# A change to a kernel

A Trainium2 kernel in Tile for eight cores. Each change is traced through the code before it is run; then its result is given, and at the end why.

## The kernel

This version passes the check below. Parts that the changes do not touch are left out, as marked.

~~~python
import math
import ml_dtypes
import numpy as np
import concourse.bass as bass
from concourse import mybir
F32 = mybir.dt.float32
BF = mybir.dt.bfloat16
I32 = mybir.dt.int32
U8 = mybir.dt.uint8
I16 = mybir.dt.int16
F16 = mybir.dt.float16
AF = mybir.ActivationFunctionType
OP = mybir.AluOpType
AX = mybir.AxisListType
PSUM = bass.MemoryType.PSUM
DRAM = bass.MemoryType.DRAM
ALL = ("core_a", "core_b", "hbm")
GROUPS = [list(range(8))]
S = 512
D = 128
NH = 16
NE = 6
CAP = 128
EPS0 = 1e-4
RP = 96
STAND = 44.0
BITS = 24
def input_shard_spec():
    return {
        "L0_attn_X": (ALL, None, None),
        "L0_ffn_W1": (ALL, None, None, None),
        "L0_ffn_b1": (ALL, None, None),
        "L0_ffn_W2": (ALL, None, None, None),
        "L0_ffn_b2": (ALL, None, None),
    }
def _bf(a):
    return np.asarray(a, np.float32).astype(ml_dtypes.bfloat16)
def _tables():
    p = np.arange(128)
    t = {}
    t["ident"] = _bf(np.eye(128))
    t["identf"] = np.eye(128, dtype=np.float32)
    perm = np.zeros((128, 128), np.float32)
    for k in range(64):
        perm[2 * k + 1, 2 * k] = 1.0
        perm[2 * k, 2 * k + 1] = -1.0
    t["perm"] = _bf(perm)
    w = np.exp(np.arange(0, D, 2) * (-math.log(10000.0) / D))
    wf = np.repeat(w, 2)
    a = np.arange(S) + 1
    t["cosT"] = np.cos(wf[:, None] * a[None]).astype(np.float32)
    t["sinT"] = np.sin(wf[:, None] * a[None]).astype(np.float32)
    jj = np.arange(2 * S)
    pe = np.zeros((D, 2 * S))
    pe[0::2] = np.sin(w[:, None] * jj)
    pe[1::2] = np.cos(w[:, None] * jj)
    bs = np.zeros((RP, D))
    bs[:64, :64] = np.eye(64)
    bs[64:, 64:] = np.linalg.svd(pe[64:], full_matrices=False)[0][:, : RP - 64].T
    t["bsT"] = _bf(bs.T)
    pc = bs @ pe
    t["peU"], t["peL"] = _bf(pc[:, :S]), _bf(pc[:, S:])
    t["maskUT"] = np.repeat((p[:, None] >= p[None, :] + 1)[:, None, :], 2, 1).astype(np.uint8)
    t["maskUN"] = (p[None, :] >= p[:, None] + 1).astype(np.uint8)
    t["diagneg"] = _bf(-30000.0 * np.eye(128))
    hm = (p[:, None] // 8 == np.arange(16)[None, :]).astype(np.float32)
    t["hmask"] = hm
    t["hblk"] = _bf(hm)
    sel = np.zeros((16, 16, 128), np.float32)
    for h in range(16):
        sel[h, h] = 1.0
    t["selh"] = _bf(sel)
    md = np.ones((128, 4, 16), np.float32)
    md[127, 3] = 0.0
    t["maskD"] = md
    q = np.arange(96)
    half, r, e = q // 48, (q % 48) // 6, q % 6
    order = r * 2 + half
    t["eblk"] = _bf(e[:, None] == e[None, :])
    t["etri"] = _bf((e[:, None] == e[None, :]) & (order[:, None] < order[None, :]))
    em = (e[:, None] == np.arange(6)[None, :]).astype(np.float32)
    t["emask"] = em
    t["ecb"] = _bf(em * (order * 256.0)[:, None])
    t["pow2"] = np.repeat((0.5 ** np.arange(1, BITS + 2))[None], 96, 0).astype(np.float32)
    t["iota_s"] = np.repeat(np.arange(128, dtype=np.float32)[None], 96, 0)
    t["iota_p"] = p.astype(np.float32)[:, None]
    t["iota_t"] = np.repeat(np.arange(512, dtype=np.int16)[None], 128, 0)
    sq = np.zeros((128, 2, 8, 32), np.float32)
    for pp in range(8):
        for hl in range(2):
            rows = slice(64 * hl, 64 * hl + 64)
            sq[rows, 0, pp, 2 * pp + hl] = 0.25
            sq[rows, 1, pp, 16 + 2 * pp + hl] = 1.0
    t["selsq"] = _bf(sq)
    t["ones2"] = np.ones((2, 8, 512), ml_dtypes.bfloat16)
    t["offs"] = np.repeat((512.0 * np.arange(8))[:, None], 128, 1).astype(np.float32)
    return t
def kernel(tc, ins, outs):
    nc = tc.nc
    out = outs[0]
    V, A, G, T, SY = nc.vector, nc.scalar, nc.gpsimd, nc.tensor, nc.sync
# ... lines 102 to 105 left out
    with es:
# ... lines 107 to 111 left out
        dram = es.enter_context(tc.tile_pool(name="drm", bufs=1, space=DRAM))
        def pbig(dt=F32):
            return big.tile([128, 1024], dt, name="pbig", tag="pbig")
        def pacc():
            return acc.tile([128, 512], F32, name="pacc", tag="pacc")
        def pout():
            return outp.tile([128, 512], F32, name="po", tag="po")
        def pmm(dt=F32):
            return mm.tile([128, 512], dt, name="pmm", tag="pmm")
        def ctile(shape, dt, name):
            return cst.tile(shape, dt, name=name)
        X = ctile([128, 4, 128], BF, "X")
        SY.dma_start(out=X[:], in_=ins["L0_attn_X"][:, :, :].rearrange("o (c p) d -> p (o c) d", p=128))
        Win = ctile([128, NH, 4, 64], BF, "Win")
        wv = ins["L0_attn_W_in"][:, :].rearrange("d (h k e) -> d h k e", h=NH, k=4)
        for i in range(4):
            (SY if i % 2 else A).dma_start(out=Win[:, 4 * i : 4 * i + 4], in_=wv[:, 4 * i : 4 * i + 4])
        binr = ctile([128, 2, NH, 64], BF, "binr")
        V.memset(binr[:], 0.0)
        e0 = ctile([128, 128], BF, "e0")
        V.memset(e0[:], 0.0)
        V.memset(e0[0:1, :], 1.0)
        bqr = ctile([8, 2, 2, 64], BF, "bqr")
        bi = ins["L0_attn_b_in"][:]
        for i in range(2):
            SY.dma_start(out=bqr[:, i], in_=bi.rearrange("(p s k e) -> k p s e", s=2, k=4, e=64)[i])
            SY.dma_start(out=binr[0:1, i], in_=bi.rearrange("(o h k e) -> k o h e", o=1, h=NH, k=4)[2 + i])
        def tab(name, eng=SY):
            h = tabs[name]
            t = ctile(list(h.shape), h.dtype, "t_" + name)
            eng.dma_start(out=t[:], in_=h[:])
            return t
        ident = tab("ident")
        selsq = tab("selsq")
        onesb = ctile([128, 512], BF, "onesb")
# ... lines 147 to 154 left out
        def layernorm(src, dst, pool, nm):
            st = pool.tile([128, 4, 6], F32, name=nm + "st")
            mv = pool.tile([128, 4, 2], F32, name=nm + "mv")
# ... lines 158 to 161 left out
            sd = pool.tile([128, 4], F32, name=nm + "sd")
            A.activation(out=sd[:], in_=mv[:, :, 1], func=AF.Sqrt, bias=cbias[:, 2:3])
            rs = pool.tile([128, 4], F32, name=nm + "rs")
# ... lines 165 to 168 left out
        dh = dram.tile([3, 32, 2, 512], BF, name="dh")
        with tc.sbuf_pool(name="l0", bufs=1) as l0, tc.sbuf_pool(name="l0w", bufs=2) as l0w, tc.sbuf_pool(name="l0g", bufs=10) as l0g, tc.sbuf_pool(name="l0l", bufs=6) as l0l, tc.manual_schedule():
            QA = l0.tile([128, 8, 2, 512], BF, name="QA")
            KA = l0.tile([128, 8, 2, 512], BF, name="KA")
# ... lines 173 to 177 left out
            XT = l0.tile([128, 512], BF, name="XT")
# ... lines 179 to 185 left out
            bqc = l0.tile([128, 2, 8], F32, name="bqc")
            V.tensor_scalar(out=bqc[:, 0], in0=ps[:, 0:8], scalar1=-2.0, scalar2=None, op0=OP.mult)
            V.tensor_copy(bqc[:, 1], ps[:, 8:16])
            Wqk = l0.tile([128, 2, NH, 64], BF, name="Wqk")
# ... lines 190 to 192 left out
            QP = l0.tile([128, 8, 512], BF, name="QP")
            KP = l0.tile([128, 8, 512], BF, name="KP")
            VA = l0.tile([128, 4, NH, 65], BF, name="VA")
            G.memset(VA[:, :, :, 64:65], 1.0)
            GT = l0.tile([128, 4, NH, 64], BF, name="GT")
            HT = l0.tile([128, 8, 512], BF, name="HT")
            sqs = {}
            def proj_qk(pp):
                for k, dst in ((0, QP), (1, KP)):
                    ps = pmm()
                    T.matmul(ps[:], lhsT=Wqk[:, k, 2 * pp : 2 * pp + 2, :].rearrange("p h e -> p (h e)"), rhs=XT[:], start=True, stop=True)
                    if k == 0:
                        A.activation(out=dst[:, pp, :], in_=ps[:], func=AF.Identity, bias=bqc[:, 0, pp : pp + 1], scale=-2.0)
                    else:
                        V.tensor_scalar(out=dst[:, pp, :], in0=ps[:], scalar1=bqc[:, 1, pp : pp + 1], scalar2=None, op0=OP.add)
            def squares(pp, eng):
                for k, src in ((0, QP), (1, KP)):
                    sqs[k, pp] = l0w.tile([128, 512], BF, name=f"sq{k}", bufs=3)
                    eng.tensor_tensor(out=sqs[k, pp][:], in0=src[:, pp, :], in1=src[:, pp, :], op=OP.mult)
            def move(pairs):
                p0, p1 = pairs[0], pairs[-1] + 1
                for src, dst in ((QP, QA), (KP, KA)):
                    SY.dma_start(out=dst[0:64, p0:p1, 0, :], in_=src[0:64, p0:p1, :])
                    SY.dma_start(out=dst[64:128, p0:p1, 1, :], in_=src[64:128, p0:p1, :])
            def norms(gi, pairs):
                pa = pacc()
                n = len(pairs)
                for pi, pp in enumerate(pairs):
                    for k in range(2):
                        T.matmul(pa[0:32, :], lhsT=selsq[:, k, pp, :], rhs=sqs[k, pp][:], start=(pi == 0 and k == 0), stop=(pi == n - 1 and k == 1))
                return pa
            def aux(gi, pairs, pa):
                p0, p1 = pairs[0], pairs[-1] + 1
                hl = l0w.tile([32, 2, 512], BF, name="hl")
                V.tensor_copy(hl[:, 0, :], pa[0:32, :])
                V.tensor_tensor(out=hl[:, 1, :], in0=pa[0:32, :], in1=hl[:, 0, :], op=OP.subtract)
                SY.dma_start(out=dh[gi], in_=hl[:])
                dv = dh[gi].rearrange("(k p s) a t -> k s a p t", k=2, s=2)
                for s_ in range(2):
                    for k, dst in ((0, QA), (1, KA)):
                        SY.dma_start(out=dst[64 * (1 - s_) + 2 * k : 64 * (1 - s_) + 2 * k + 2, p0:p1, s_, :], in_=dv[k, s_, :, p0:p1, :])
            def proj_vg(c, hh, k, dst, eng):
                ps = pmm()
                hs = slice(8 * hh, 8 * hh + 8)
                T.matmul(ps[:], lhsT=XT[:, 128 * c : 128 * c + 128], rhs=Win[:, hs, 2 + k, :], start=True, stop=False)
                T.matmul(ps[:], lhsT=e0[:], rhs=binr[:, k, hs, :], start=False, stop=True)
                src = ps[:].rearrange("p (h e) -> p h e", h=8)
                if eng is A:
                    A.copy(out=dst, in_=src)
                else:
                    V.tensor_copy(dst, src)
            gt, lt_ = {}, {}
            def distances(h):
                pp, s_ = h // 2, h % 2
                gt[h] = l0g.tile([128, 4, 512], BF, name="g")
                for c2 in range(2):
                    ps = pbig()
                    for ci in range(2):
                        c = 2 * c2 + ci
                        T.matmul(ps[:, 512 * ci : 512 * ci + 512], lhsT=KA[:, pp, s_, 128 * c : 128 * c + 128], rhs=QA[:, pp, s_, :], start=True, stop=True)
                    V.tensor_scalar(out=gt[h][:, 2 * c2 : 2 * c2 + 2, :], in0=ps[:].rearrange("p (c t) -> p c t", c=2), scalar1=0.0, scalar2=None, op0=OP.max)
            def logs(h):
                lt_[h] = l0l.tile([128, 4, 512], F16, name="L")
                A.activation(out=lt_[h][:], in_=gt[h][:], func=AF.Ln, bias=cbias[:, 0:1])
            def sigm(h):
                A.activation(out=gt[h][:], in_=lt_[h][:], func=AF.Sigmoid, bias=cbias[:, 1:2], scale=-0.5)
            hp = {}
            def square(h):
                rr = gt[h]
                (G if h in (2, 6, 10, 12) else V).tensor_tensor(out=rr[:], in0=rr[:], in1=rr[:], op=OP.mult)
            pvs = {}
            def average(h):
                pa = pacc()
                pv = pvs[h] = pa[:, 0:260].rearrange("p (c e) -> p c e", c=4)
                for tcx in range(4):
                    for c in range(4):
                        T.matmul(pv[:, tcx, :], lhsT=gt[h][:, c, 128 * tcx : 128 * tcx + 128], rhs=VA[:, c, h, :], start=(c == 0), stop=(c == 3))
            def normalise(h):
                pv = pvs[h]
                rec = l0w.tile([128, 4, 1], F32, name="rec")
                V.tensor_scalar(out=rec[:], in0=pv[:, :, 64:65], scalar1=EPS0**3, scalar2=None, op0=OP.add)
                V.reciprocal(out=rec[:], in_=rec[:])
                an = l0w.tile([128, 4, 64], BF, name="an")
                V.tensor_tensor(out=an[:], in0=pv[:, :, 0:64], in1=rec[:].to_broadcast([128, 4, 64]), op=OP.mult)
                k = h // 2
                if h % 2 == 0:
                    hp[k] = l0w.tile([128, 4, 2, 64], BF, name="Hp")
                (V if h == 15 else G).tensor_tensor(out=hp[k][:, :, h % 2, :], in0=an[:], in1=GT[:, :, h, :], op=OP.mult)
            def project(k):
                pt = pmm(BF)
                for tcx in range(4):
                    T.transpose(pt[:, 128 * tcx : 128 * tcx + 128], hp[k][:, tcx].rearrange("p a e -> p (a e)"), ident[:])
                V.tensor_copy(HT[:, k, :], pt[:])
                for c in range(4):
                    T.matmul(po[:, 128 * c : 128 * c + 128], lhsT=HT[:, k, 128 * c : 128 * c + 128], rhs=Wout[:, k, :], start=False, stop=(k == 7 and c == 3))
            batches = [list(range(0, 4)), list(range(4, 10)), list(range(10, 16))]
            g0, g1, g2 = [0, 1], [2, 3, 4], [5, 6, 7]
            def vproj(i):
                c, hh = i // 2, i % 2
                proj_vg(c, hh, 0, VA[:, c, 8 * hh : 8 * hh + 8, 0:64], A if hh == 0 else V)
            def gproj(i):
                c, hh = i // 2, i % 2
                proj_vg(c, hh, 1, GT[:, c, 8 * hh : 8 * hh + 8, :], A if hh == 0 else V)
# ... lines 296 to 303 left out
            aux(0, g0, pa)
            def row(name, n, eng=SY):
                t = ctile([1, n], BF, "r_" + name)
                eng.dma_start(out=t[:], in_=ins[name].flatten().rearrange("(o n) -> o n", o=1) if len(ins[name].shape) > 1 else ins[name][:].rearrange("(o n) -> o n", o=1))
                return t
            def mat(name, eng=SY):
                t = ctile([128, int(np.prod(ins[name].shape)) // 128], BF, "m_" + name)
                eng.dma_start(out=t[:], in_=ins[name][:, :])
                return t
            Wout = ctile([128, 8, 128], BF, "Wout")
            SY.dma_start(out=Wout[:], in_=ins["L0_attn_W_out"][:, :].rearrange("(k p) d -> p k d", p=128))
            bout = row("L0_attn_b_out", 128)
            for i in range(2, 8):
# ... lines 317 to 344 left out
            gproj(7)
            identf = tab("identf")
            Wr = ctile([48, 128], BF, "Wr")
            SY.dma_start(out=Wr[:], in_=ins["L0_ffn_Wr"][:, :])
            WrL = ctile([NE, 128], BF, "WrL")
            SY.dma_start(out=WrL[:], in_=ins["L0_ffn_Wr"][bass.ds(pid * NE, NE), :])
            offs = ctile([128, 1], F32, "offs")
            SY.dma_start(out=offs[:], in_=tabs["offs"][bass.ds(pid, 1), :].rearrange("o p -> p o"))
            eblk, etri, emask, ecb = tab("eblk"), tab("etri"), tab("emask"), tab("ecb")
            pow2, iota_s, iota_p, iota_t = tab("pow2"), tab("iota_s"), tab("iota_p"), tab("iota_t")
            perm, cosT, sinT, bsT = tab("perm"), tab("cosT"), tab("sinT"), tab("bsT")
            maskUT, maskUN, diagneg = tab("maskUT"), tab("maskUN"), tab("diagneg")
            hmask, hblk, selh, maskD = tab("hmask"), tab("hblk"), tab("selh"), tab("maskD")
            Wq, Wk, Wv, Wp, Wo = (mat("L1_attn_W" + c) for c in "qkvpo")
            gate, w0, w1 = mat("L1_ffn_gate_w"), mat("L1_ffn_w0"), mat("L1_ffn_w1")
            bv, bo = row("L1_attn_bv", 128), row("L1_attn_bo", 128)
            b01 = ctile([1, 256], BF, "b01")
            SY.dma_start(out=b01[:, 0:128], in_=ins["L1_ffn_b0"][:].rearrange("(o n) -> o n", o=1))
            SY.dma_start(out=b01[:, 128:256], in_=ins["L1_ffn_b1"][:].rearrange("(o n) -> o n", o=1))
            colb = ctile([128, 6], BF, "colb")
            for i, nm in enumerate(["ln_g", "ln_b", "bq", "bk"]):
                SY.dma_start(out=colb[:, i : i + 1], in_=ins["L1_attn_" + nm][:].rearrange("(p o) -> p o", o=1))
            for i, nm in enumerate(["u_bias", "v_bias"]):
                SY.dma_start(out=colb[:, 4 + i : 5 + i], in_=ins["L1_attn_" + nm][:, :].rearrange("h (d o) -> (h d) o", o=1))
            col = ctile([128, 6], F32, "col")
            bout4 = l0.tile([1, 4, 128], BF, name="bout4")
            V.tensor_copy(bout4[:], bout[:].unsqueeze(1).to_broadcast([1, 4, 128]))
            po = pout()
            T.matmul(po[:], lhsT=onesb[0:1, 0:128], rhs=bout4[:].rearrange("o c d -> o (c d)"), start=True, stop=False)
            pend = []
            def drain(n):
                while len(pend) > n:
                    h = pend.pop(0)
                    average(h)
                    normalise(h)
                    if h % 2 == 0 and h > 0:
                        project(h // 2 - 1)
            for b, hs in enumerate(batches):
                nxt = batches[b + 1] if b + 1 < len(batches) else []
                for i in range(max(len(hs), len(nxt))):
                    if i < len(hs):
                        sigm(hs[i])
                    if i < len(nxt):
                        distances(nxt[i])
                    if i < len(hs):
                        square(hs[i])
                        pend.append(hs[i])
                    drain(1)
                for h in nxt:
                    logs(h)
            drain(0)
            project(7)
            xs = l0.tile([128, 4, 128], F32, name="xs0")
# ... lines 398 to 400 left out
        zr = l1c.tile([128, NH, 514], BF, name="zr")
        LL = l1c.tile([128, 8, 512], BF, name="LL")
        LU = l1c.tile([128, 8, 512], BF, name="LU")
        WpM, WsM = l1c.tile([128, NH, 128], BF, name="WpM"), l1c.tile([128, NH, 128], BF, name="WsM")
        VB, VS = l1c.tile([128, 4, NH, 9], BF, name="VB"), l1c.tile([128, 4, NH, 9], BF, name="VS")
        w01T = l1c.tile([128, 256], BF, name="w01T")
        gatef = l1c.tile([128, 8], F32, name="gatef")
        wpt = l1c.tile([128, 2, 128], BF, name="wpt")
        dq = dram.tile([128, 512], BF, name="dq")
        dk = dram.tile([128, 512], BF, name="dk")
        V.tensor_copy(col[:], colb[:])
        x2 = ctile([128, 4, 128], F32, "x2")
        with tc.sbuf_pool(name="moe", bufs=1) as mo, tc.sbuf_pool(name="moew", bufs=2) as mw:
            def mt(shape, dt, nm):
                return mo.tile(shape, dt, name=nm)
            W1 = mt([128, NE, 4, 128], BF, "W1")
            for e in range(NE):
                G.dma_start(out=W1[:, e], in_=ins["L0_ffn_W1"][e, :, :, :].rearrange("s d m -> d s m"))
            W2 = mt([128, NE, 4, 32], BF, "W2")
            G.dma_start(out=W2[:], in_=ins["L0_ffn_W2"][:, :, :, :].rearrange("e s m k -> m (e s) k").rearrange("m (e s) k -> m e s k", e=NE))
            b1 = mt([1, NE, 4, 128], BF, "b1")
            SY.dma_start(out=b1[:], in_=ins["L0_ffn_b1"][:, :, :].rearrange("(o e) s m -> o e s m", o=1))
            b2 = mt([1, NE, 128], BF, "b2")
            SY.dma_start(out=b2[:], in_=ins["L0_ffn_b2"][:, :, :].rearrange("(o e) s k -> o e (s k)", o=1))
            x1b = mt([128, 4, 128], BF, "x1b")
            V.tensor_copy(x1b[:], x1[:])
            xtab = dram.tile([8, 4, 128, 128], BF, name="xtab")
            lg = mt([96, 256], F32, "lg")
            x1T = mt([128, 512], BF, "x1T")
            pt = pmm(BF)
            for c in range(4):
                T.transpose(pt[:, 128 * c : 128 * c + 128], x1b[:, c, :], ident[:])
            V.tensor_copy(x1T[:], pt[:])
            WrT = mt([128, 54], BF, "WrT")
            pt = pmm(BF)
            T.transpose(pt[:, 0:48], Wr[:], ident[0:48, 0:48])
            T.transpose(pt[:, 48:54], WrL[:], ident[0:NE, 0:NE])
            V.tensor_copy(WrT[:], pt[:, 0:54])
            pl = pmm()
            T.matmul(pl[0:48, :], lhsT=WrT[:, 0:48], rhs=x1T[:], start=True, stop=True)
            lgo = mt([48, 2, 256], F32, "lgo")
            V.tensor_copy(lgo[:], pl[0:48, :].rearrange("p (a b) -> p a b", a=2))
            with tc.collective(replica_groups=GROUPS, shared_outs=[lg[:], xtab[:]], sems=2) as cc:
                s0, s1 = cc.sems
                n = 0
                for hf in range(2):
                    n += cc.remote_dma_broadcast_einops(lg[48 * hf : 48 * hf + 48, :], lgo[:, hf, :], remote_sem=s0, rearrange="R (S e) t -> S (R e) t")
                n1 = cc.remote_dma_broadcast_einops(xtab[:, :, :, :].rearrange("r c p d -> r p c d"), x1b[:], remote_sem=s1, repeat="R p c d -> S R p c d")
                cc.wait_inc(s0, n, acquire=[lg[:]])
                cc.wait_inc(s1, n1, acquire=[xtab[:]])
            G.memset(zr[RP:128, :, :], 0.0)
            G.memset(zr[0:RP, :, 512:514], 0.0)
            for L, nm in ((LL, "peL"), (LU, "peU")):
                G.memset(L[RP:128, :, :], 0.0)
                SY.dma_start(out=L[0:RP], in_=tabs[nm][:, :].unsqueeze(1).to_broadcast([RP, 8, 512]))
            ps = pmm()
            T.matmul(ps[:, 0:128], lhsT=Wp[:], rhs=ident[:], start=True, stop=True)
            T.matmul(ps[:, 128:256], lhsT=Wp[:], rhs=perm[:], start=True, stop=True)
            V.tensor_copy(wpt[:], ps[:, 0:256].rearrange("p (a f) -> p a f", a=2))
            for i, wm in enumerate((WpM, WsM)):
                G.tensor_tensor(out=wm[:], in0=wpt[:, i : i + 1, :].to_broadcast([128, NH, 128]), in1=hmask[:].unsqueeze(2).to_broadcast([128, NH, 128]), op=OP.mult)
            G.memset(VB[:, :, :, 8:9], 1.0)
            G.memset(VS[:, :, :, 8:9], 1.0)
            pt = pmm(BF)
            T.transpose(pt[:, 0:128], w0[:], ident[:])
            T.transpose(pt[:, 128:256], w1[:], ident[:])
            V.tensor_copy(w01T[:], pt[:, 0:256])
            V.tensor_copy(gatef[:], gate[:])
            mx = mt([96, 2], F32, "mx")
            V.tensor_reduce(out=mx[:, 0:1], in_=lg[:], axis=AX.X, op=OP.max)
            V.tensor_reduce(out=mx[:, 1:2], in_=lg[:], axis=AX.X, op=OP.min, negate=True)
            pr = pmm()
            T.transpose(pr[0:1, 0:96], mx[:, 0:1], identf[0:96, 0:96])
            T.transpose(pr[0:1, 96:192], mx[:, 1:2], identf[0:96, 0:96])
            g6 = mt([1, 2, NE], F32, "g6")
            V.tensor_reduce(out=g6[:], in_=pr[0:1, 0:192].rearrange("p (a g e) -> p a e g", a=2, e=NE), axis=AX.X, op=OP.max)
            g96 = mt([1, 2, 16, NE], F32, "g96")
            for a in range(2):
                V.tensor_copy(g96[:, a], g6[:, a : a + 1, :].to_broadcast([1, 16, NE]))
            pr = pmm()
            T.matmul(pr[0:96, 0:1], lhsT=g96[:, 0].rearrange("p g e -> p (g e)"), rhs=onesf[0:1, 0:1], start=True, stop=True)
            T.matmul(pr[0:96, 1:2], lhsT=g96[:, 1].rearrange("p g e -> p (g e)"), rhs=onesf[0:1, 0:1], start=True, stop=True)
            T.matmul(pr[:, 8 : 8 + NE], lhsT=onesf[0:1, :], rhs=g6[:, 0, :], start=True, stop=True)
            nmax = mt([128, NE], F32, "nmax")
            V.tensor_scalar(out=nmax[:], in0=pr[:, 8 : 8 + NE], scalar1=-1.0, scalar2=None, op0=OP.mult)
            bnd = mt([96, 2], F32, "bnd")
            V.tensor_copy(bnd[:], pr[0:96, 0:2])
            width = mt([96, 1], F32, "width")
            V.tensor_tensor(out=width[:], in0=bnd[:, 0:1], in1=bnd[:, 1:2], op=OP.add)
            V.tensor_scalar(out=width[:], in0=width[:], scalar1=1.0001, scalar2=1e-6, op0=OP.mult, op1=OP.add)
            steps = mt([96, BITS + 1], F32, "steps")
            V.tensor_scalar(out=steps[:], in0=pow2[:], scalar1=width[:], scalar2=None, op0=OP.mult)
            lo = mt([96, 1], F32, "lo0")
            V.tensor_scalar(out=lo[:], in0=bnd[:, 1:2], scalar1=-1.00001, scalar2=None, op0=OP.mult)
            mid = mw.tile([96, 1], F32, name="mid")
            V.tensor_tensor(out=mid[:], in0=lo[:], in1=steps[:, 0:1], op=OP.add)
            junk = mt([128, 256], BF, "junk")
            for k in range(BITS):
                cnt = mw.tile([96, 1], BF, name="cnt")
                V.tensor_scalar(out=junk[0:96, :], in0=lg[:], scalar1=mid[:], scalar2=None, op0=OP.is_ge, op1=OP.add, accum_out=cnt[:])
                pc = pmm()
                T.matmul(pc[0:96, 0:1], lhsT=eblk[:], rhs=cnt[:], start=True, stop=True)
                u = mw.tile([96, 1], F32, name="u")
                V.tensor_scalar(out=u[:], in0=pc[0:96, 0:1], scalar1=CAP - 0.5, scalar2=steps[:, k : k + 1], op0=OP.is_ge, op1=OP.mult)
                mid2 = mw.tile([96, 1], F32, name="mid")
                V.scalar_tensor_tensor(out=mid2[:], in0=u[:], scalar=steps[:, k + 1 : k + 2], in1=mid[:], op0=OP.subtract, op1=OP.add)
                mid = mid2
            lo = mt([96, 1], F32, "lo")
            V.tensor_tensor(out=lo[:], in0=mid[:], in1=steps[:, BITS : BITS + 1], op=OP.subtract)
            hi = mt([96, 1], F32, "hi")
            V.tensor_tensor(out=hi[:], in0=mid[:], in1=steps[:, BITS : BITS + 1], op=OP.add)
            dm = mt([96, 256], BF, "dm")
            am = mt([96, 256], BF, "am")
            tot = mt([96, 2], BF, "tot")
            V.tensor_scalar(out=dm[:], in0=lg[:], scalar1=hi[:], scalar2=None, op0=OP.is_ge, op1=OP.add, accum_out=tot[:, 0:1])
            V.scalar_tensor_tensor(out=am[:], in0=lg[:], scalar=lo[:], in1=dm[:], op0=OP.is_ge, op1=OP.subtract)
            zer = mt([96, 256], BF, "zer")
            V.memset(zer[:], 0.0)
            asc = mt([96, 256], F32, "asc")
            V.tensor_tensor_scan(out=asc[:], data0=onesb[0:96, 0:256], data1=am[:], initial=0.0, op0=OP.mult, op1=OP.add)
            V.tensor_copy(tot[:, 1:2], asc[:, 255:256])
            pc = pmm()
            T.matmul(pc[0:96, 0:1], lhsT=eblk[:], rhs=tot[:, 0:1], start=True, stop=False)
            T.matmul(pc[0:96, 0:1], lhsT=etri[:], rhs=tot[:, 1:2], start=False, stop=True)
            lim = mt([96, 1], F32, "lim")
            V.tensor_scalar(out=lim[:], in0=pc[0:96, 0:1], scalar1=-1.0, scalar2=CAP + 0.5, op0=OP.mult, op1=OP.add)
            V.scalar_tensor_tensor(out=am[:], in0=asc[:], scalar=lim[:], in1=am[:], op0=OP.is_le, op1=OP.mult)
            V.tensor_tensor(out=dm[:], in0=dm[:], in1=am[:], op=OP.add)
            pre = mt([96, 256], F32, "pre")
            V.tensor_tensor_scan(out=pre[:], data0=onesb[0:96, 0:256], data1=dm[:], initial=0.0, op0=OP.mult, op1=OP.add)
            totb = mt([96, 1], BF, "totb")
            V.tensor_copy(totb[:], pre[:, 255:256])
            pc = pmm()
            T.matmul(pc[0:96, 0:1], lhsT=etri[:], rhs=totb[:], start=True, stop=True)
            base = mt([96, 2], F32, "base")
            V.tensor_copy(base[:, 0:1], pc[0:96, 0:1])
            V.tensor_tensor(out=base[:, 1:2], in0=base[:, 0:1], in1=pre[:, 255:256], op=OP.add)
            Tp = mt([96, 256], BF, "Tp")
            V.tensor_scalar(out=Tp[:], in0=pre[:], scalar1=base[:, 0:1], scalar2=255.0, op0=OP.add, op1=OP.min)
            oh = mt([96, 128], BF, "oh")
            V.tensor_scalar(out=oh[:], in0=iota_s[:], scalar1=base[:, 0:1], scalar2=None, op0=OP.is_ge)
            V.scalar_tensor_tensor(out=oh[:], in0=iota_s[:], scalar=base[:, 1:2], in1=oh[:], op0=OP.is_lt, op1=OP.mult)
            Tb = mt([96, NE, 256], BF, "Tb")
            for e in range(NE):
                V.tensor_scalar(out=Tb[:, e], in0=Tp[:], scalar1=emask[:, e : e + 1], scalar2=None, op0=OP.mult)
            pos = mt([128, NE], F32, "pos")
            for e2 in range(3):
                pc = pmm()
                for ei in range(2):
                    e = 2 * e2 + ei
                    T.matmul(pc[:, 256 * ei : 256 * ei + 256], lhsT=oh[:], rhs=Tb[:, e, :], start=True, stop=True)
                    V.tensor_scalar(out=junk[:], in0=pc[:, 256 * ei : 256 * ei + 256], scalar1=iota_p[:], scalar2=None, op0=OP.is_le, op1=OP.add, accum_out=pos[:, e : e + 1])
            pc = pmm()
            T.matmul(pc[:, 0:NE], lhsT=oh[:], rhs=ecb[:], start=True, stop=True)
            idxf = mt([128, NE], F32, "idxf")
            V.tensor_tensor(out=idxf[:], in0=pc[:, 0:NE], in1=pos[:], op=OP.add)
            idx = mt([128, NE], I32, "idx")
            V.tensor_copy(idx[:], idxf[:])
            idxa = mt([128, 8, NE], F32, "idxa")
            ya = mt([128, 8, NE, 128], BF, "ya")
            yl = mt([128, NE, 128], BF, "yl")
            with tc.collective(replica_groups=GROUPS, shared_outs=[idxa[:]], sems=1) as cc:
                (s0,) = cc.sems
                n = cc.remote_dma_broadcast_einops(idxa[:], idxf[:], remote_sem=s0, repeat="R p e -> S p R e")
                cc.wait_inc(s0, n, acquire=[idxa[:]])
            xflat = xtab[:, :, :, :].rearrange("r c p d -> (r c p) d")
            xgT = mt([128, NE, 128], BF, "xgT")
            pw = pout()
            for e in range(NE):
                xg = mt([128, 128], BF, f"xg{e}")
                G.indirect_dma_start(out=xg[:], out_offset=None, in_=xflat, in_offset=bass.IndirectOffsetOnAxis(ap=idx[:, e : e + 1], axis=0))
                pt = pmm(BF)
                T.transpose(pt[:, 0:128], xg[:], ident[:])
                V.tensor_copy(xgT[:, e, :], pt[:, 0:128])
                T.matmul(pw[:, NE * e : NE * e + NE], lhsT=xgT[:, e, :], rhs=WrT[:, 48:54], start=True, stop=True)
            ew = mt([128, NE], F32, "ew")
            for e in range(NE):
                A.activation(out=ew[:, e : e + 1], in_=pw[:, 7 * e : 7 * e + 1], func=AF.Exp, bias=nmax[:, e : e + 1])
            pc = pmm()
            T.matmul(pc[:, 0:NE], lhsT=onesf[:], rhs=ew[:], start=True, stop=True)
            wr = mt([128, NE], F32, "wr")
            V.reciprocal(out=wr[:], in_=pc[:, 0:NE])
            V.tensor_tensor(out=wr[:], in0=wr[:], in1=ew[:], op=OP.mult)
            for e in range(NE):
                ph = pmm()
                for s in range(4):
                    o = ph[:, 128 * s : 128 * s + 128]
                    T.matmul(o, lhsT=W1[:, e, s, :], rhs=xgT[:, e, :], start=True, stop=False)
                    T.matmul(o, lhsT=b1[:, e, s, :], rhs=onesb[0:1, 0:128], start=False, stop=True)
                hT = mw.tile([128, 512], BF, name="hT")
                A.activation(out=hT[:], in_=ph[:], func=AF.Gelu)
                py = pacc()
                for s in range(4):
                    o = py[:, 32 * s : 32 * s + 32]
                    T.matmul(o, lhsT=hT[:, 128 * s : 128 * s + 128], rhs=W2[:, e, s, :], start=True, stop=False)
                    T.matmul(o, lhsT=onesb[0:1, 0:128], rhs=b2[:, e, 32 * s : 32 * s + 32], start=False, stop=True)
                V.tensor_scalar(out=yl[:, e, :], in0=py[:, 0:128], scalar1=wr[:, e : e + 1], scalar2=None, op0=OP.mult)
            with tc.collective(replica_groups=GROUPS, shared_outs=[ya[:]], sems=1) as cc:
                (s0,) = cc.sems
                n = cc.remote_dma_broadcast_einops(ya[:], yl[:], remote_sem=s0, repeat="R p e d -> S p R e d")
                cc.wait_inc(s0, n, acquire=[ya[:]])
            idl = mt([128, 8, NE], F32, "idl")
            V.tensor_scalar(out=idl[:], in0=idxa[:], scalar1=offs[:], scalar2=None, op0=OP.subtract)
            Oe = mt([128, 48, 512], BF, "Oe")
            px = pout()
            for r in range(8):
                for e in range(NE):
                    V.tensor_scalar(out=Oe[:, r * NE + e, :], in0=iota_t[:], scalar1=idl[:, r, e : e + 1], scalar2=None, op0=OP.is_equal)
            for c in range(4):
                for q in range(48):
# ... lines 611 to 613 left out
            layernorm(xs, x2, mo, "ln1")
        x3 = ctile([128, 4, 128], F32, "x3")
        l1 = es.enter_context(tc.sbuf_pool(name="l1", bufs=1))
        l1w = es.enter_context(tc.sbuf_pool(name="l1w", bufs=2))
        def lt(shape, dt, nm):
            return l1.tile(shape, dt, name=nm)
# ... lines 620 to 622 left out
        V.memset(xnT[:, 512:513], 0.0)
        pt = pmm()
        for c in range(4):
            T.transpose(pt[:, 128 * c : 128 * c + 128], xn[:, c, :], identf[:])
        V.tensor_scalar(out=xnT[:, 0:512], in0=pt[:], scalar1=col[:, 0:1], scalar2=col[:, 1:2], op0=OP.mult, op1=OP.add)
        bqu = lt([128, 2], F32, "bqu")
        V.tensor_scalar(out=bqu[:], in0=col[:, 4:6], scalar1=col[:, 2:3], scalar2=None, op0=OP.add)
        scale = 8.0**-0.5
        ps = pmm()
        T.matmul(ps[:], lhsT=Wq[:], rhs=xnT[:, 0:512], start=True, stop=True)
        quT, qvT = lt([128, 512], BF, "quT"), lt([128, 512], BF, "qvT")
        V.tensor_scalar(out=qvT[:], in0=ps[:], scalar1=bqu[:, 1:2], scalar2=scale, op0=OP.add, op1=OP.mult)
        V.tensor_scalar(out=quT[:], in0=ps[:], scalar1=bqu[:, 0:1], scalar2=scale, op0=OP.add, op1=OP.mult)
        SY.dma_start(out=dq[:, :], in_=quT[:])
        ps = pmm()
        T.matmul(ps[:], lhsT=Wk[:], rhs=xnT[:, 0:512], start=True, stop=True)
        kT = lt([128, 513], BF, "kT")
        V.memset(kT[:, 512:513], 0.0)
        V.tensor_scalar(out=kT[:, 0:512], in0=ps[:], scalar1=col[:, 3:4], scalar2=None, op0=OP.add)
        A.dma_start(out=dk[:, :], in_=kT[:, 0:512])
        dkv = dk[:, :].rearrange("(g p) t -> p g t", p=16)
        A.dma_start(out=LL[RP : RP + 16], in_=dkv)
        SY.dma_start(out=LU[RP + 16 : RP + 32], in_=dkv)
        dqv = dq[:, :].rearrange("(g s d) t -> s d g t", s=2, d=8)
        zrv = zr[:].rearrange("p (g s) t -> p g s t", s=2)
# ... lines 648 to 658 left out
        G.tensor_tensor(out=prod[:], in0=quT[:], in1=kT[:, 1:513], op=OP.mult)
# ... lines 660 to 663 left out
        V.tensor_scalar(out=cdm[:], in0=maskD[:], scalar1=1.0, scalar2=30000.0, op0=OP.subtract, op1=OP.mult)
        V.tensor_tensor(out=cdm[:], in0=pd[:, 0:64].rearrange("p (c h) -> p c h", c=4), in1=cdm[:], op=OP.add)
        def rotated(h):
            z = l1w.tile([128, 512], BF, name="z")
            zc, zs = l1w.tile([128, 512], BF, name="zc"), l1w.tile([128, 512], BF, name="zs")
            for wm, tb, zz in ((WpM, cosT, zc), (WsM, sinT, zs)):
                ps = pmm()
                T.matmul(ps[:], lhsT=wm[:, h, :], rhs=qvT[:], start=True, stop=True)
                V.tensor_tensor(out=zz[:], in0=ps[:], in1=tb[:], op=OP.mult)
            G.tensor_tensor(out=z[:], in0=zc[:], in1=zs[:], op=OP.add)
            ps = pmm()
            T.matmul(ps[0:RP, :], lhsT=bsT[:], rhs=z[:], start=True, stop=True)
            A.copy(out=zr[0:RP, h, 0:512], in_=ps[0:RP, :])
        def weights(h, nmT):
            g = h // 2
            E = l1w.tile([128, 4, 512], BF, name="E")
# ... lines 680 to 685 left out
            for J2 in range(2):
                ps = pbig()
                for Ji in range(2):
                    J = 2 * J2 + Ji
# ... lines 690 to 703 left out
        def averages(h, E, oA):
            for I in range(4):
                o = oA[I // 2][:, 256 * (I % 2) + 9 * h : 256 * (I % 2) + 9 * h + 9]
                for J in range(4):
                    T.matmul(o, lhsT=E[:, J, 128 * I : 128 * I + 128], rhs=VB[:, J, h, :], start=(J == 0), stop=(J == 3))
        def attend(nmb, nmT, check):
# ... lines 710 to 722 left out
            for h in range(NH):
                E = weights(h, nmT)
# ... lines 725 to 851 left out
~~~

## The check

Each version is built for the chip and then run in the instruction-level simulator with its race detector on. The run must end, and the outputs must be finite and agree with the reference within bounds. A version can fail by a data race, a semaphore race, a deadlock, NaN or inf, wrong values, a read of memory that it has not written, or a refusal by the build. The simulator fills memory that was never written with NaN and refuses most reads of bytes that still belong to an earlier tile. Tile gives a tile its slot at its first write; tiles of one tag take their slots in the order in which the code first writes them, while other ready work may be reordered; a deadlock over slots is found when the kernel is built.

## Change 1, to the kernel above

~~~diff
--- before.py
+++ after.py
@@ -24,7 +24,7 @@
 EPS0 = 1e-4
 RP = 96
 STAND = 44.0
-BITS = 24
+ROUNDS = 10
 def input_shard_spec():
     return {
         "L0_attn_X": (ALL, None, None),
@@ -81,7 +81,15 @@
     em = (e[:, None] == np.arange(6)[None, :]).astype(np.float32)
     t["emask"] = em
     t["ecb"] = _bf(em * (order * 256.0)[:, None])
-    t["pow2"] = np.repeat((0.5 ** np.arange(1, BITS + 2))[None], 96, 0).astype(np.float32)
+    st = np.zeros((96, ROUNDS + 1, 4), np.float32)
+    for k in range(ROUNDS + 1):
+        st[:, k, 0] = 0.25 ** (k + 1)
+        st[:, k, 1:4] = 0.25 ** (k + 1) * np.arange(1, 4)
+    t["steps"] = st
+    t["eneg"] = _bf(-0.5 * (e[:, None] == e[None, :]))
+    bs3 = np.zeros((128, 3), np.float32)
+    bs3[0, :2] = 2048.0
+    t["base3"] = _bf(bs3)
     t["iota_s"] = np.repeat(np.arange(128, dtype=np.float32)[None], 96, 0)
     t["iota_p"] = p.astype(np.float32)[:, None]
     t["iota_t"] = np.repeat(np.arange(512, dtype=np.int16)[None], 128, 0)
@@ -351,7 +359,8 @@
             offs = ctile([128, 1], F32, "offs")
             SY.dma_start(out=offs[:], in_=tabs["offs"][bass.ds(pid, 1), :].rearrange("o p -> p o"))
             eblk, etri, emask, ecb = tab("eblk"), tab("etri"), tab("emask"), tab("ecb")
-            pow2, iota_s, iota_p, iota_t = tab("pow2"), tab("iota_s"), tab("iota_p"), tab("iota_t")
+            eneg, base3 = tab("eneg"), tab("base3")
+            steps0, iota_s, iota_p, iota_t = tab("steps"), tab("iota_s"), tab("iota_p"), tab("iota_t")
             perm, cosT, sinT, bsT = tab("perm"), tab("cosT"), tab("sinT"), tab("bsT")
             maskUT, maskUN, diagneg = tab("maskUT"), tab("maskUN"), tab("diagneg")
             hmask, hblk, selh, maskD = tab("hmask"), tab("hblk"), tab("selh"), tab("maskD")
@@ -409,19 +418,22 @@
         dq = dram.tile([128, 512], BF, name="dq")
         dk = dram.tile([128, 512], BF, name="dk")
         V.tensor_copy(col[:], colb[:])
+        iota_h = ctile([128, 1], F32, "iota_h")
+        V.tensor_scalar(out=iota_h[:], in0=iota_p[:], scalar1=0.5, scalar2=None, op0=OP.add)
         x2 = ctile([128, 4, 128], F32, "x2")
         with tc.sbuf_pool(name="moe", bufs=1) as mo, tc.sbuf_pool(name="moew", bufs=2) as mw:
             def mt(shape, dt, nm):
                 return mo.tile(shape, dt, name=nm)
             W1 = mt([128, NE, 4, 128], BF, "W1")
             for e in range(NE):
-                G.dma_start(out=W1[:, e], in_=ins["L0_ffn_W1"][e, :, :, :].rearrange("s d m -> d s m"))
+                SY.dma_start(out=W1[:, e], in_=ins["L0_ffn_W1"][e, :, :, :].rearrange("s d m -> d s m"))
             W2 = mt([128, NE, 4, 32], BF, "W2")
-            G.dma_start(out=W2[:], in_=ins["L0_ffn_W2"][:, :, :, :].rearrange("e s m k -> m (e s) k").rearrange("m (e s) k -> m e s k", e=NE))
-            b1 = mt([1, NE, 4, 128], BF, "b1")
-            SY.dma_start(out=b1[:], in_=ins["L0_ffn_b1"][:, :, :].rearrange("(o e) s m -> o e s m", o=1))
-            b2 = mt([1, NE, 128], BF, "b2")
-            SY.dma_start(out=b2[:], in_=ins["L0_ffn_b2"][:, :, :].rearrange("(o e) s k -> o e (s k)", o=1))
+            SY.dma_start(out=W2[:], in_=ins["L0_ffn_W2"][:, :, :, :].rearrange("e s m k -> m (e s) k").rearrange("m (e s) k -> m e s k", e=NE))
+            b1r = mt([24, 128], BF, "b1r")
+            SY.dma_start(out=b1r[:], in_=ins["L0_ffn_b1"][:, :, :].rearrange("e s m -> (e s) m"))
+            b2 = mt([128, NE, 128], BF, "b2")
+            G.memset(b2[:], 0.0)
+            SY.dma_start(out=b2[0:1], in_=ins["L0_ffn_b2"][:, :, :].rearrange("(o e) s k -> o e (s k)", o=1))
             x1b = mt([128, 4, 128], BF, "x1b")
             V.tensor_copy(x1b[:], x1[:])
             xtab = dram.tile([8, 4, 128, 128], BF, name="xtab")
@@ -436,6 +448,10 @@
             T.transpose(pt[:, 0:48], Wr[:], ident[0:48, 0:48])
             T.transpose(pt[:, 48:54], WrL[:], ident[0:NE, 0:NE])
             V.tensor_copy(WrT[:], pt[:, 0:54])
+            b1c = mt([128, NE, 4], F32, "b1c")
+            pt = pmm(BF)
+            T.transpose(pt[:, 0:24], b1r[:], ident[0:24, 0:24])
+            V.tensor_copy(b1c[:], pt[:, 0:24].rearrange("p (e s) -> p e s", e=NE))
             pl = pmm()
             T.matmul(pl[0:48, :], lhsT=WrT[:, 0:48], rhs=x1T[:], start=True, stop=True)
             lgo = mt([48, 2, 256], F32, "lgo")
@@ -488,70 +504,82 @@
             width = mt([96, 1], F32, "width")
             V.tensor_tensor(out=width[:], in0=bnd[:, 0:1], in1=bnd[:, 1:2], op=OP.add)
             V.tensor_scalar(out=width[:], in0=width[:], scalar1=1.0001, scalar2=1e-6, op0=OP.mult, op1=OP.add)
-            steps = mt([96, BITS + 1], F32, "steps")
-            V.tensor_scalar(out=steps[:], in0=pow2[:], scalar1=width[:], scalar2=None, op0=OP.mult)
             lo = mt([96, 1], F32, "lo0")
             V.tensor_scalar(out=lo[:], in0=bnd[:, 1:2], scalar1=-1.00001, scalar2=None, op0=OP.mult)
-            mid = mw.tile([96, 1], F32, name="mid")
-            V.tensor_tensor(out=mid[:], in0=lo[:], in1=steps[:, 0:1], op=OP.add)
+            steps = mt([96, ROUNDS + 1, 4], F32, "steps")
+            V.tensor_scalar(out=steps[:], in0=steps0[:], scalar1=width[:], scalar2=None, op0=OP.mult)
+            mid = mw.tile([96, 3], F32, name="mid")
+            V.tensor_scalar(out=mid[:], in0=steps[:, 0, 1:4], scalar1=lo[:], scalar2=None, op0=OP.add)
+            dstep = mt([96, ROUNDS, 3], F32, "dstep")
+            V.tensor_tensor(out=dstep[:], in0=steps[:, 1:, 1:4], in1=steps[:, :ROUNDS, 1:4], op=OP.subtract)
             junk = mt([128, 256], BF, "junk")
-            for k in range(BITS):
-                cnt = mw.tile([96, 1], BF, name="cnt")
-                V.tensor_scalar(out=junk[0:96, :], in0=lg[:], scalar1=mid[:], scalar2=None, op0=OP.is_ge, op1=OP.add, accum_out=cnt[:])
+            jact = mt([128, 256], BF, "jact")
+            for k in range(ROUNDS):
+                cnt = mw.tile([96, 3], BF, name="cnt")
+                for j in range(2):
+                  with nc.allow_low_precision(reason="integers of magnitude at most 256 are exact in bfloat16"):
+                    A.activation(out=jact[0:96, :], in_=lg[:], func=AF.Sign, scale=-1.0, bias=mid[:, j : j + 1], accum_out=cnt[:, j : j + 1])
+                V.tensor_scalar(out=junk[0:96, :], in0=lg[:], scalar1=mid[:, 2:3], scalar2=None, op0=OP.is_ge, op1=OP.add, accum_out=cnt[:, 2:3])
                 pc = pmm()
-                T.matmul(pc[0:96, 0:1], lhsT=eblk[:], rhs=cnt[:], start=True, stop=True)
-                u = mw.tile([96, 1], F32, name="u")
-                V.tensor_scalar(out=u[:], in0=pc[0:96, 0:1], scalar1=CAP - 0.5, scalar2=steps[:, k : k + 1], op0=OP.is_ge, op1=OP.mult)
-                mid2 = mw.tile([96, 1], F32, name="mid")
-                V.scalar_tensor_tensor(out=mid2[:], in0=u[:], scalar=steps[:, k + 1 : k + 2], in1=mid[:], op0=OP.subtract, op1=OP.add)
-                mid = mid2
+                T.matmul(pc[0:96, 0:3], lhsT=e0[:, 0:96], rhs=base3[:], start=True, stop=False)
+                T.matmul(pc[0:96, 2:3], lhsT=eblk[:], rhs=cnt[:, 2:3], start=False, stop=False)
+                T.matmul(pc[0:96, 0:2], lhsT=eneg[:], rhs=cnt[:, 0:2], start=False, stop=True)
+                nxt = mw.tile([96, 3], F32, name="nxt")
+                V.tensor_tensor(out=nxt[:], in0=mid[:], in1=dstep[:, k, :], op=OP.add)
+                u = mw.tile([96, 3], F32, name="u")
+                n = mw.tile([96, 1], F32, name="n")
+                V.tensor_scalar(out=u[:], in0=pc[0:96, 0:3], scalar1=CAP - 0.5, scalar2=None, op0=OP.is_ge, op1=OP.add, accum_out=n[:])
+                mid = mw.tile([96, 3], F32, name="mid")
+                V.scalar_tensor_tensor(out=mid[:], in0=n[:].to_broadcast([96, 3]), scalar=steps[:, k, 0:1], in1=nxt[:], op0=OP.mult, op1=OP.add)
             lo = mt([96, 1], F32, "lo")
-            V.tensor_tensor(out=lo[:], in0=mid[:], in1=steps[:, BITS : BITS + 1], op=OP.subtract)
+            V.tensor_tensor(out=lo[:], in0=mid[:, 0:1], in1=steps[:, ROUNDS, 1:2], op=OP.subtract)
             hi = mt([96, 1], F32, "hi")
-            V.tensor_tensor(out=hi[:], in0=mid[:], in1=steps[:, BITS : BITS + 1], op=OP.add)
+            V.tensor_tensor(out=hi[:], in0=mid[:, 2:3], in1=steps[:, ROUNDS, 1:2], op=OP.add)
             dm = mt([96, 256], BF, "dm")
             am = mt([96, 256], BF, "am")
-            tot = mt([96, 2], BF, "tot")
-            V.tensor_scalar(out=dm[:], in0=lg[:], scalar1=hi[:], scalar2=None, op0=OP.is_ge, op1=OP.add, accum_out=tot[:, 0:1])
+            tot = mt([96, 1], BF, "tot")
+            V.tensor_scalar(out=dm[:], in0=lg[:], scalar1=hi[:], scalar2=None, op0=OP.is_gt)
             V.scalar_tensor_tensor(out=am[:], in0=lg[:], scalar=lo[:], in1=dm[:], op0=OP.is_ge, op1=OP.subtract)
-            zer = mt([96, 256], BF, "zer")
-            V.memset(zer[:], 0.0)
-            asc = mt([96, 256], F32, "asc")
+            asc, dsc = mt([96, 256], F32, "asc"), mt([96, 256], F32, "dsc")
             V.tensor_tensor_scan(out=asc[:], data0=onesb[0:96, 0:256], data1=am[:], initial=0.0, op0=OP.mult, op1=OP.add)
-            V.tensor_copy(tot[:, 1:2], asc[:, 255:256])
+            tot2 = mt([96, 2], BF, "tot2")
+            V.tensor_copy(tot2[:, 1:2], asc[:, 255:256])
+            V.tensor_tensor_scan(out=dsc[:], data0=onesb[0:96, 0:256], data1=dm[:], initial=0.0, op0=OP.mult, op1=OP.add)
+            V.tensor_copy(tot2[:, 0:1], dsc[:, 255:256])
             pc = pmm()
-            T.matmul(pc[0:96, 0:1], lhsT=eblk[:], rhs=tot[:, 0:1], start=True, stop=False)
-            T.matmul(pc[0:96, 0:1], lhsT=etri[:], rhs=tot[:, 1:2], start=False, stop=True)
+            T.matmul(pc[0:96, 0:1], lhsT=eblk[:], rhs=tot2[:, 0:1], start=True, stop=False)
+            T.matmul(pc[0:96, 0:1], lhsT=etri[:], rhs=tot2[:, 1:2], start=False, stop=True)
             lim = mt([96, 1], F32, "lim")
-            V.tensor_scalar(out=lim[:], in0=pc[0:96, 0:1], scalar1=-1.0, scalar2=CAP + 0.5, op0=OP.mult, op1=OP.add)
-            V.scalar_tensor_tensor(out=am[:], in0=asc[:], scalar=lim[:], in1=am[:], op0=OP.is_le, op1=OP.mult)
-            V.tensor_tensor(out=dm[:], in0=dm[:], in1=am[:], op=OP.add)
+            V.tensor_scalar(out=lim[:], in0=pc[0:96, 0:1], scalar1=-1.0, scalar2=float(CAP), op0=OP.mult, op1=OP.add)
+            V.tensor_scalar(out=lim[:], in0=lim[:], scalar1=0.0, scalar2=None, op0=OP.max)
             pre = mt([96, 256], F32, "pre")
-            V.tensor_tensor_scan(out=pre[:], data0=onesb[0:96, 0:256], data1=dm[:], initial=0.0, op0=OP.mult, op1=OP.add)
-            totb = mt([96, 1], BF, "totb")
-            V.tensor_copy(totb[:], pre[:, 255:256])
+            V.scalar_tensor_tensor(out=pre[:], in0=asc[:], scalar=lim[:], in1=dsc[:], op0=OP.min, op1=OP.add)
+            V.tensor_copy(tot[:], pre[:, 255:256])
             pc = pmm()
-            T.matmul(pc[0:96, 0:1], lhsT=etri[:], rhs=totb[:], start=True, stop=True)
+            T.matmul(pc[0:96, 0:1], lhsT=etri[:], rhs=tot[:], start=True, stop=True)
             base = mt([96, 2], F32, "base")
             V.tensor_copy(base[:, 0:1], pc[0:96, 0:1])
             V.tensor_tensor(out=base[:, 1:2], in0=base[:, 0:1], in1=pre[:, 255:256], op=OP.add)
-            Tp = mt([96, 256], BF, "Tp")
-            V.tensor_scalar(out=Tp[:], in0=pre[:], scalar1=base[:, 0:1], scalar2=255.0, op0=OP.add, op1=OP.min)
             oh = mt([96, 128], BF, "oh")
             V.tensor_scalar(out=oh[:], in0=iota_s[:], scalar1=base[:, 0:1], scalar2=None, op0=OP.is_ge)
             V.scalar_tensor_tensor(out=oh[:], in0=iota_s[:], scalar=base[:, 1:2], in1=oh[:], op0=OP.is_lt, op1=OP.mult)
+            Tp = mt([96, 256], BF, "Tp")
+            V.tensor_scalar(out=Tp[:], in0=pre[:], scalar1=base[:, 0:1], scalar2=255.0, op0=OP.add, op1=OP.min)
             Tb = mt([96, NE, 256], BF, "Tb")
             for e in range(NE):
                 V.tensor_scalar(out=Tb[:, e], in0=Tp[:], scalar1=emask[:, e : e + 1], scalar2=None, op0=OP.mult)
             pos = mt([128, NE], F32, "pos")
+            psg = mt([128, 3], F32, "psg")
             for e2 in range(3):
                 pc = pmm()
                 for ei in range(2):
                     e = 2 * e2 + ei
                     T.matmul(pc[:, 256 * ei : 256 * ei + 256], lhsT=oh[:], rhs=Tb[:, e, :], start=True, stop=True)
-                    V.tensor_scalar(out=junk[:], in0=pc[:, 256 * ei : 256 * ei + 256], scalar1=iota_p[:], scalar2=None, op0=OP.is_le, op1=OP.add, accum_out=pos[:, e : e + 1])
+                V.tensor_scalar(out=junk[:], in0=pc[:, 0:256], scalar1=iota_p[:], scalar2=None, op0=OP.is_le, op1=OP.add, accum_out=pos[:, 2 * e2 : 2 * e2 + 1])
+                A.activation(out=jact[:], in_=pc[:, 256:512], func=AF.Sign, scale=-1.0, bias=iota_h[:], accum_out=psg[:, e2 : e2 + 1])
             pc = pmm()
             T.matmul(pc[:, 0:NE], lhsT=oh[:], rhs=ecb[:], start=True, stop=True)
+            V.tensor_scalar(out=pos[:].rearrange("p (a b) -> p a b", b=2)[:, :, 1], in0=psg[:], scalar1=0.5, scalar2=128.0, op0=OP.mult, op1=OP.add)
             idxf = mt([128, NE], F32, "idxf")
             V.tensor_tensor(out=idxf[:], in0=pc[:, 0:NE], in1=pos[:], op=OP.add)
             idx = mt([128, NE], I32, "idx")
@@ -573,28 +601,27 @@
                 T.transpose(pt[:, 0:128], xg[:], ident[:])
                 V.tensor_copy(xgT[:, e, :], pt[:, 0:128])
                 T.matmul(pw[:, NE * e : NE * e + NE], lhsT=xgT[:, e, :], rhs=WrT[:, 48:54], start=True, stop=True)
+            pyb = pbig()
+            for e in range(NE):
+                ph = pmm()
+                hT = mw.tile([128, 512], BF, name="hT")
+                for s_ in range(4):
+                    T.matmul(ph[:, 128 * s_ : 128 * s_ + 128], lhsT=W1[:, e, s_, :], rhs=xgT[:, e, :], start=True, stop=True)
+                for s_ in range(4):
+                    A.activation(out=hT[:, 128 * s_ : 128 * s_ + 128], in_=ph[:, 128 * s_ : 128 * s_ + 128], func=AF.Gelu, bias=b1c[:, e, s_ : s_ + 1])
+                o = pyb[:, 128 * e : 128 * e + 128]
+                T.matmul(o, lhsT=e0[:], rhs=b2[:, e, :], start=True, stop=False)
+                for s_ in range(4):
+                    T.matmul(o[:, 32 * s_ : 32 * s_ + 32], lhsT=hT[:, 128 * s_ : 128 * s_ + 128], rhs=W2[:, e, s_, :], start=False, stop=(s_ == 3))
             ew = mt([128, NE], F32, "ew")
-            for e in range(NE):
-                A.activation(out=ew[:, e : e + 1], in_=pw[:, 7 * e : 7 * e + 1], func=AF.Exp, bias=nmax[:, e : e + 1])
+            V.tensor_tensor(out=ew[:], in0=pw[:, 0:42].rearrange("p (e k) -> p e k", k=7)[:, :, 0], in1=nmax[:], op=OP.add)
+            A.activation(out=ew[:], in_=ew[:], func=AF.Exp)
             pc = pmm()
             T.matmul(pc[:, 0:NE], lhsT=onesf[:], rhs=ew[:], start=True, stop=True)
             wr = mt([128, NE], F32, "wr")
             V.reciprocal(out=wr[:], in_=pc[:, 0:NE])
             V.tensor_tensor(out=wr[:], in0=wr[:], in1=ew[:], op=OP.mult)
-            for e in range(NE):
-                ph = pmm()
-                for s in range(4):
-                    o = ph[:, 128 * s : 128 * s + 128]
-                    T.matmul(o, lhsT=W1[:, e, s, :], rhs=xgT[:, e, :], start=True, stop=False)
-                    T.matmul(o, lhsT=b1[:, e, s, :], rhs=onesb[0:1, 0:128], start=False, stop=True)
-                hT = mw.tile([128, 512], BF, name="hT")
-                A.activation(out=hT[:], in_=ph[:], func=AF.Gelu)
-                py = pacc()
-                for s in range(4):
-                    o = py[:, 32 * s : 32 * s + 32]
-                    T.matmul(o, lhsT=hT[:, 128 * s : 128 * s + 128], rhs=W2[:, e, s, :], start=True, stop=False)
-                    T.matmul(o, lhsT=onesb[0:1, 0:128], rhs=b2[:, e, 32 * s : 32 * s + 32], start=False, stop=True)
-                V.tensor_scalar(out=yl[:, e, :], in0=py[:, 0:128], scalar1=wr[:, e : e + 1], scalar2=None, op0=OP.mult)
+            V.tensor_tensor(out=yl[:], in0=pyb[:, 0:768].rearrange("p (e d) -> p e d", e=NE), in1=wr[:].unsqueeze(2).to_broadcast([128, NE, 128]), op=OP.mult)
             with tc.collective(replica_groups=GROUPS, shared_outs=[ya[:]], sems=1) as cc:
                 (s0,) = cc.sems
                 n = cc.remote_dma_broadcast_einops(ya[:], yl[:], remote_sem=s0, repeat="R p e d -> S p R e d")
~~~

### Trace

1. Hunks in order.
   - `BITS` becomes `ROUNDS = 10`.
   - Tables: `pow2` is replaced by `steps` [96,11,4]; `eneg` and `base3` are added.
   - Loads of `eneg`, `base3` and `steps0`; new tile `iota_h` [128,1].
   - `W1` and `W2` loads move from `G` to `SY`; `b1r` [24,128] replaces `b1`; `b2` grows to 128 partitions.
   - `b1c` comes from a transpose through a `pmm` tile.
   - The threshold search becomes four-way, with tags `mid`, `cnt`, `nxt`, `u`, `n` in `mw` (bufs 2).
   - Selection uses scans `asc` and `dsc`; `pos` is split between Vector and Scalar.
   - Expert outputs collect in one `pbig` tile; the softmax weights move after the experts.

2. Names and tables. `e` and `order` exist before `steps`, `eneg` and `base3` are built. `BITS` had three kinds of use (the table, the loop, lo/hi) and all are replaced. How `tabs` is filled is left out, but `tab(name)` reads the handle's own shape and dtype. `iota_h` reads `iota_p`, loaded earlier. The local `n` is overwritten by `n = cc.remote_dma_broadcast_einops(...)` before any wait uses it. The list `nxt` was last used in the batches loop.

3. DMA queues. Could `SY` refuse a load that `G` accepted? The Trainium skill says casting during DMA belongs to the GpSimd queue. `X`, two of the four parts of `Win`, and the old `b1` and `b2` were loaded into BF tiles on `SY`, from the same input family. The dtypes of `W1` and `W2` are not printed, so a small doubt stays. Descriptors: `W1` has 512 runs of 256 B per expert and `W2` has 3072 runs of 64 B, so at most 192 per engine, far below 65,535.

4. Bias bytes. `G.memset(b2[:], 0.0)` writes all partitions, then the DMA writes `b2[0:1]`; Tile orders overlapping writes. `e0` has ones on row 0 and zeros elsewhere, so `e0.T @ b2[:, e, :]` is b2 on every token row. `b1r` is (e s) by m; its transpose [24,128] -> [128,24] uses `ident[0:24, 0:24]`, and `b1c[:, e, s]` sits on partition m, the partition that `ph` holds m on.

5. Counts. `sign(mid - lg)` summed over a row is lt − gt, of magnitude at most 256, exact in BF. `eneg` makes (gt − lt)/2 over 16 rows, and `base3` adds 2048 = 4096/2, giving gt + eq/2. At gt=127, eq=1 this is 127.5, and `is_ge` 127.5 holds, agreeing with ge=128. Column 2 gets base 0 plus the true ge count. The bf16 accumulator sits inside `allow_low_precision`; the Vector one is of the old form.

6. PSUM bits in `pc`. The first matmul, `start=True`, writes columns 0:3 on 96 partitions, setting their bits; the next, with `start=False`, adds to column 2; the third adds to columns 0:2. Operands: K=128 then 96, M=96. All are TensorE writes in one tile, issued in order.

7. Search arithmetic with width w. Trip 0: mids are lo + w/4·(1,2,3); n of them pass; `nxt` adds w/16·j − w/4·j; the new mid adds n·w/4, so it is lo + n·w/4 + j·w/16. Trip 5 uses `steps[:, 5, 0]` = w/4^6 and `dstep[:, 5]` = row 6 minus row 5. Trip 9 uses row 10 minus row 9; row 10 exists. After it, lo = mid0 − w/4^11 and hi = mid2 + w/4^11, a bracket of w/4^10. Row 10 slices 1:2 hold 1·w/4^11, as needed.

8. Is a 20-bit bracket too wide? For w near 6 it is about 6e-6. Only a second score inside the same bracket would be chosen by position instead of value. With fp32 scores and 4096 candidates that is improbable, not impossible. fp32 drift of mids over ten rounds is a few ulp, smaller than the bracket at such scores; the earlier 24-bit bracket was near one ulp already.

9. Slots. `mid` starts in slot 0; trip 0 writes slot 1; trip 1 writes slot 0, whose last reader is trip 0's `nxt`. `cnt`, `nxt`, `u` and `n` each have readers in their own trip. `n` is written by the accumulator output and read with a broadcast to [96,3]. No cycle arises.

10. Selection. `dsc` counts lg > hi, `asc` counts the in-bracket ones. lim = max(128 − total above − in-bracket of earlier rows, 0). min(asc, lim) is exactly the running count of accepted ties, so `pre` equals the old scan of the combined mask. `tot2` columns are integers up to 256 and both are copied before the two matmuls. Without the clamp a negative lim would subtract; `op0=OP.max` handles that.

11. Positions. Sign of p + 0.5 − value never meets zero, as values are integers: sum = 2·le − 256, so 0.5·sum + 128 = le. Column 1 of each pair of `pos` receives it, [128,3] on both sides, before `idxf`. Vector and Scalar read halves of one bank; Tile serialises such pairs within a tensor, so no collision.

12. `pyb`. Experts 0..3 fill bank 0 (512 columns), experts 4 and 5 bank 1; no output straddles. Could expert 1's `start=True` clear bits while expert 0 still adds, since expert 1's bias needs only `e0` and `b2`? The Trainium skill says such a second start wipes the open group's bits. Here the matmuls share a tile and bank, for which Tile keeps TensorE queue order; expert 0's four `start=False` matmuls are written before expert 1's bias. Trip e=5 closes bank 1 in the same way. Later clears touch bits, not data.

13. `ph` takes four one-shot groups before Scalar reads; earlier columns keep their data. `hT` rotates over two slots. The one `pbig` tile has no competitor in this stretch and is released after `yl`; `pw` is read before `px = pout()`.

14. Softmax. `pw[:, 0:42]` split by 7, index 0, reads columns 0,7,...,35; the written range ends at 35, so nothing unwritten is touched. `nmax` is −max. Each Vector instruction has at most one PSUM tensor input.

15. Space. Removing `b1` frees 6144 B and `zer` 512 B; `dsc` adds 1024, `jact` 512, and small tables a few hundred bytes in the constant pool, which also lives beside the left-out attention tiles. Growth is small.

16. Weighing. No step found a fault. The riskiest access is the `pyb` accumulation across six groups, closed by program order on TensorE within one tile. The remaining doubts include the coarser bracket and builder acceptance of the Sign accumulator form. The forecast is that it passes.

Verdict before the run: it passes the check (chance of passing: 80 in 100).

### Result

The version passed the check.

## Why change 1 passed

A near version was refused by the build:

~~~text
ValueError: Not accumulating in float32! This might be a precision bug. Fix or silence `with nc.allow_low_precision(reason=...):`
~~~

From that version to this one:

~~~diff
--- before.py
+++ after.py
@@ -518,4 +518,5 @@
                 cnt = mw.tile([96, 3], BF, name="cnt")
                 for j in range(2):
+                  with nc.allow_low_precision(reason="integers of magnitude at most 256 are exact in bfloat16"):
                     A.activation(out=jact[0:96, :], in_=lg[:], func=AF.Sign, scale=-1.0, bias=mid[:, j : j + 1], accum_out=cnt[:, j : j + 1])
                 V.tensor_scalar(out=junk[0:96, :], in0=lg[:], scalar1=mid[:, 2:3], scalar2=None, op0=OP.is_ge, op1=OP.add, accum_out=cnt[:, 2:3])
~~~

The place where the change could most easily have been refused is the new Scalar accumulator into a bfloat16 tile: `cnt = mw.tile([96, 3], BF, name="cnt")` with `accum_out=cnt[:, j : j + 1]`. The near version has the same instruction without the `with` line, and the build stopped with "Not accumulating in float32!". Its only differing line is `with nc.allow_low_precision(reason="integers of magnitude at most 256 are exact in bfloat16"):`, so that line silences the check. The rule comes from the message.

The exemption is sound. Each row of `lg` has 256 entries, so a sum of signs lies between -256 and 256, and bfloat16 holds those integers exactly. The product with `eneg` is accumulated in PSUM in fp32, and `base3` adds 2048, half of 16 × 256. The result is the count above the threshold plus half the ties; compared with 127.5, it can differ from the old count only at exact ties.

The Vector line beside it also accumulates into bfloat16, stands outside the `with`, and was built in both passing versions. The message names no instruction; the differing line shows which one it meant. The other new Scalar accumulator goes to `psg`, which is F32.

On a chip. No chip run of this version is shown, and a pass in the simulator leaves that open.

The trace in hindsight. Step 5 decided it: it places the bf16 accumulator "inside `allow_low_precision`" and bounds the sum by 256.

Step 5's example, "agreeing with ge=128", holds for that one tie; with two ties at 126 above, the form gives 127 against 128. That is a limit the step leaves unsaid, and the tie handling after the loop covers only scores inside the bracket.

Step 15's "a few hundred bytes in the constant pool" holds: before padding, per partition `steps` takes 176, `eneg` 192, `base3` 6 and `iota_h` 4, which is 378, but `pow2` frees 100, so the net is 278.

Step 9 is false about `u`: no line of the new loop reads it. Only its accumulator output `n` feeds the next `mid`, and here the unread tile `u` closes no cycle over slots, so the step's conclusion stands. Step 2's list of the uses of `BITS` leaves out the shape of the tile `steps`, which the diff also replaces.

The pass settles the dtype doubt of step 3 and the Sign accumulator. Steps 2 and 15 rested partly on left-out lines.

To carry over. When a reduction with `accum_out` moves to the Scalar engine, check the dtype of its destination: if it is below float32, look for the `allow_low_precision` block and confirm by range that its reason is true.
